# A change to a kernel

A Trainium2 kernel in raw Bass. Each change is traced through the code before it is run; then its result is given, and at the end why.

## The inputs

From the reference program:

~~~python
kernel_name = 'mk_conv_attn_hybrid_d4_conv_nchw512_r4_ca5826'
~~~

The reference program's inputs, by name, type and shape:

~~~text
x: float32 [4, 128, 16, 32]
L0_conv_w_qkv: float32 [128, 384]
L0_conv_b_qkv: float32 [384]
L0_conv_w_out: float32 [128, 128]
L0_conv_b_out: float32 [128]
L0_conv_gamma1: float32 [128]
L0_conv_beta1: float32 [128]
L0_conv_gamma2: float32 [128]
L0_conv_beta2: float32 [128]
L1_conv_Wq: float32 [192, 128]
L1_conv_Wk: float32 [192, 128]
L1_conv_Wv: float32 [128, 128]
L1_conv_Wout: float32 [128, 128]
L1_conv_bout: float32 [128]
L2_attn_in_proj_weight: float32 [384, 128]
L2_attn_in_proj_bias: float32 [384]
L2_attn_out_weight: float32 [128, 128]
L2_attn_out_bias: float32 [128]
L2_ffn_W1: float32 [512, 128]
L2_ffn_b1: float32 [512]
L2_ffn_W2: float32 [512, 512]
L2_ffn_b2: float32 [512]
L2_ffn_W3: float32 [128, 512]
L2_ffn_b3: float32 [128]
L3_attn_Wq: float32 [128, 128]
L3_attn_Wk: float32 [128, 128]
L3_attn_Wv: float32 [128, 128]
L3_attn_Wff1: float32 [128, 128]
L3_attn_bff1: float32 [128]
L3_attn_Wff2: float32 [128, 128]
L3_attn_bff2: float32 [128]
L3_ffn_gate_w: float32 [8, 128]
L3_ffn_base_w1: float32 [8, 256, 128]
L3_ffn_spline_w1: float32 [8, 256, 128, 8]
L3_ffn_scaler_w1: float32 [8, 256, 128]
L3_ffn_base_w2: float32 [8, 256, 128]
L3_ffn_spline_w2: float32 [8, 256, 128, 8]
L3_ffn_scaler_w2: float32 [8, 256, 128]
L3_ffn_base_w3: float32 [8, 128, 256]
L3_ffn_spline_w3: float32 [8, 128, 256, 8]
L3_ffn_scaler_w3: float32 [8, 128, 256]
~~~

## The kernel

This version passes the check below. Parts that the changes do not touch are left out, as marked.

~~~python
from contextlib import ExitStack
import numpy as np
import concourse.bass as bass
from concourse import mybir
F32 = mybir.dt.float32
BF16 = mybir.dt.bfloat16
F16 = mybir.dt.float16
ALU = mybir.AluOpType
ACT = mybir.ActivationFunctionType
AX = mybir.AxisListType
B = 4
C = 128
S = 512
# ... lines 14 to 19 left out
KH = HID // P
# ... lines 21 to 27 left out
STEPS = S - 1
DT = 1.0 / STEPS
# ... lines 30 to 32 left out
UN = 73
# ... lines 34 to 37 left out
class Signals:
    def __init__(self, nc, stage):
        self.nc, self.stage, self.sem, self.per, self.n = nc, stage, {}, {}, {}
    def add(self, **per):
        for name, k in per.items():
            self.sem[name] = self.nc.alloc_semaphore(name=f"{self.stage}_{name}")
            self.per[name], self.n[name] = k, 0
# ... lines 45 to 47 left out
    def seq(self, eng, ins, name, i=None):
        self.up(ins, name)
        self.wait(eng, name, self.n[name], i)
    def wait(self, eng, name, n, i=None):
        if i is None:
            if n > 0:
                eng.wait_ge(self.sem[name], n)
        elif self.per[name]:
            eng.wait_ge(self.sem[name], i * self.per[name] + n)
# ... lines 57 to 61 left out
    sg.up(pe.matmul(mean_ps, ones, src, start=True, stop=True), "ln_mean")
    sg.wait(pe, "ln_sq", k, i)
    sg.up(pe.matmul(var_ps, ones, sq, start=True, stop=True), "ln_var")
# ... lines 65 to 68 left out
    sg.up(act.activation(sd, var_ps, ACT.Sqrt, bias=eps), "ln_sd")
def layer_norm_dve(dve, sg, src, xc, sd, mean_ps, dst, k, i, gamma=None, beta=None):
# ... lines 71 to 79 left out
def inverse_root_act(act, sg, sd, var_ps, eps, var_sig, n, done):
    sg.wait(act, var_sig, n)
    sg.up(act.activation(sd, var_ps, ACT.Sqrt, bias=eps), done)
def global_attention(nc, t):
    UNITS, TASKS = HEADS * QT, 2 * B
    GROUPS = 4
    with ExitStack() as ctx:
        def sb(name, shape, dt=F32):
            return ctx.enter_context(nc.sbuf_tensor(name, shape, dt))
        def ps(name):
            return ctx.enter_context(nc.psum_tensor(name, [P, S], F32))
        sg = Signals(nc, "global")
        sg.add(ga_loads=0, ga_loads_sp=0, x_load=0, preset=0, zeros=0, zero_rows=0, ew_load=0, ew_scaled=0, ew_store=0,
               g_stats=0, g_mean=0, g_ps=0, g_means=0, g_dev=0, g_dev2=0, g_var_ps=0, g_sd=0, g_rsd=0, gx=0, small=0,
               n1_mean=0, n1_cent=0, n1_sq=0, n1_var=0, n1_sd=0, n1_rsd=0, n1_mul=0, xn=0,
               q_ps=0, k_ps=0, v_ps=0, qm=0, khat=0, vhat=0, a_ps=0, a_max=0, nm_ps=0, qhat=0, c_ps=0, prob=0, pv=0, o_copy=0,
               sum_ps=0, r_done=0, o_ps=0, o_norm=0, n2_mean=0, n2_cent=0, n2_sq=0, n2_var=0, n2_sd=0, n2_rsd=0, n2_mul=0, on=0,
               out_ps=0, x1_part=0, x1_done=0, x2_done=0, n3_mean=0, n3_cent=0, n3_sq=0, n3_var=0, n3_sd=0, n3_rsd=0, z_done=0)
# ... lines 98 to 104 left out
        rr, oT, on = sb("rr", [P, S]), sb("oT", [P, S]), sb("on", [P, S])
# ... lines 106 to 136 left out
        layer, batch = lambda n: n // B, lambda n: n % B
# ... lines 138 to 164 left out
        def project(n):
            l, b = layer(n), batch(n)
# ... lines 167 to 170 left out
        def _(pe):
# ... lines 172 to 186 left out
            def queries(n):
                x, wq, _, _, ready = project(n)
                sg.wait(pe, ready, batch(n) + 1)
                if n == 0:
                    sg.wait(pe, "n1_sd", B)
                else:
                    sg.wait(pe, "qhat", 2 * n - 2)
                    if n >= 3:
                        sg.wait(pe, "x1_part" if layer(n - 3) == 0 else "x2_done", batch(n - 3) + 1)
                if layer(n):
                    pe.matmul(pM[:], w1qe[:], emb[:], start=True, stop=False)
                sg.up(pe.matmul(pM[:], wq, x[:], start=not layer(n), stop=True), "q_ps")
            def keys(n):
                x, _, wk, _, _ = project(n)
                sg.wait(pe, "qm", 2 * n + 2)
                if layer(n):
                    pe.matmul(pM[:], w1ke[:], emb[:], start=True, stop=False)
                sg.up(pe.matmul(pM[:], wk, x[:], start=not layer(n), stop=True), "k_ps")
            def values(n):
                x, _, _, wv, _ = project(n)
                sg.wait(pe, "khat", 2 * n + 2)
                for j in range(QT):
                    o = pM[:, j * C:(j + 1) * C]
                    ins = pe.matmul(o, x[:, j * P:(j + 1) * P], wv, start=True, stop=bool(layer(n)))
                    if layer(n) == 0:
# ... lines 212 to 250 left out
            def finish(n, u):
                l, b = layer(n), batch(n)
# ... lines 253 to 319 left out
        def _(act):
# ... lines 321 to 330 left out
            def projected(n, name, dst, p):
                l, k = layer(n), 0 if name == "qm" else 2
# ... lines 333 to 360 left out
            for n in range(TASKS + 2):
                for u in range(UNITS):
                    if n >= 2:
                        if u == 1:
                            copy_o(n - 2, 1)
                        elif u == 13 and layer(n - 2) == 0:
                            sg.wait(act, "n2_cent", batch(n - 2) + 1)
                            sg.up(act.activation(sq[0][:], xc[0][:], ACT.Square), "n2_sq")
                        elif u == 16 and layer(n - 2) == 0:
# ... lines 370 to 388 left out
        def _(dve):
            def inverse(x, sig, n, done):
                sg.wait(dve, sig, n)
                sg.up(dve.reciprocal(x, x), done)
# ... lines 393 to 446 left out
            def finish(n, u):
                l, b = layer(n), batch(n)
# ... lines 449 to 468 left out
                    sg.up(dve.tensor_scalar(on[:], xc[0][:], cols[:, 5:6], cols[:, 6:7], ALU.mult, ALU.add), "on")
# ... lines 470 to 514 left out
def batch_attention(nc, t):
    with ExitStack() as ctx:
        def sb(name, shape, dt=F32):
            return ctx.enter_context(nc.sbuf_tensor(name, shape, dt))
        def ps(name):
            return ctx.enter_context(nc.psum_tensor(name, [P, S], F32))
        sg = Signals(nc, "batch")
        sg.add(ba_loads=0, zs_done=1, qkv_ps=B, qkv_done=B, ba_step=4 * B + 6, ba_shift=1, ba_exp=1, attn_done=B, ot_ps=1,
               ot_done=1, proj_ps=1, x3_done=1)
# ... lines 524 to 540 left out
                sg.up(sp.dma_start(dst, src), "ba_loads", 16)
        @block.tensor
        def _(pe):
            sg.wait(pe, "ba_loads", 16 * len(loads))
            with pe.Fori(0, QT) as i:
                sg.wait(pe, "zs_done", 1, i)
                for b in range(B):
                    if b >= 2:
                        sg.wait(pe, "qkv_done", b - 1, i)
                    pe.matmul(pq[b % 2][:, 0:3 * C], zs[:, b, :], w[:], start=True, stop=False)
                    sg.up(pe.matmul(pq[b % 2][:, 0:3 * C], one[:], brow[:], start=False, stop=True), "qkv_ps")
                for b in range(B):
                    sg.wait(pe, "attn_done", b + 1, i)
                    ins = pe.transpose(pt[:, b * P:(b + 1) * P], o[:, b, :], t.ident[:])
                sg.up(ins, "ot_ps")
                sg.wait(pe, "ot_done", 1, i)
                sg.up(pe.matmul(pp[:], wo[:], oT[:].rearrange("p b n -> p (b n)"), start=True, stop=True), "proj_ps")
        @block.scalar
        def _(act):
            with act.Fori(0, QT) as i:
                for b in range(B):
                    sg.wait(act, "qkv_ps", b + 1, i)
                    sg.up(act.activation(qkv[:, b, :], pq[b % 2][:, 0:3 * C], ACT.Copy), "qkv_done")
                sg.wait(act, "ba_shift", 1, i)
                sg.up(act.activation(sc[:], sc[:], ACT.Exp, scale=DH ** -0.5), "ba_exp")
                sg.wait(act, "ot_ps", 1, i)
                sg.up(act.activation(oT[:].rearrange("p b n -> p (b n)"), pt[:], ACT.Copy), "ot_done")
        @block.vector
        def _(dve):
            with dve.Fori(0, QT) as i:
                tile = lambda x: x[:, :, bass.ds(i * P, P)]
                sg.seq(dve, dve.tensor_scalar(zs[:], tile(t.z), 0.0, None, ALU.add), "zs_done", i)
                sg.wait(dve, "qkv_done", B, i)
                keys, values = qkv[:, :, C:2 * C], qkv[:, :, 2 * C:3 * C]
                cube = prod[:].rearrange("p (b c) -> p b c", b=B)
                for b in range(B):
                    query = qkv[:, b:b + 1, 0:C].to_broadcast([P, B, C])
                    sg.seq(dve, dve.tensor_tensor(cube, query, keys, ALU.mult), "ba_step", i)
                    sg.seq(dve, dve.tensor_reduce(sc[:, b].rearrange("p k h -> p (k h)"),
                                                  prod[:].rearrange("p (g d) -> p g d", d=DH), AX.X, ALU.add), "ba_step", i)
                bykey = sc[:].rearrange("p b k h -> p b h k")
                sg.seq(dve, dve.tensor_reduce(mx[:], bykey, AX.X, ALU.max), "ba_step", i)
                for b in range(B):
                    ins = dve.tensor_tensor(sc[:, b], sc[:, b], mx[:, b:b + 1, :].to_broadcast([P, B, HEADS]), ALU.subtract)
                    if b < B - 1:
                        sg.seq(dve, ins, "ba_step", i)
                sg.seq(dve, ins, "ba_shift", i)
                sg.wait(dve, "ba_exp", 1, i)
                sg.seq(dve, dve.tensor_reduce(rs[:], bykey, AX.X, ALU.add), "ba_step", i)
                sg.seq(dve, dve.reciprocal(rs[:], rs[:]), "ba_step", i)
                for b in range(B):
                    sg.seq(dve, dve.tensor_tensor(prod[:].rearrange("p (k h d) -> p k h d", k=B, h=HEADS),
                                                  values.rearrange("p k (h d) -> p k h d", d=DH),
                                                  sc[:, b].rearrange("p k (h o) -> p k h o", o=1).to_broadcast([P, B, HEADS, DH]),
                                                  ALU.mult), "ba_step", i)
                    sg.seq(dve, dve.tensor_reduce(o[:, b, :], prod[:].rearrange("p (k c) -> p c k", k=B), AX.X, ALU.add), "ba_step", i)
                    ob = o[:, b, :].rearrange("p (h d) -> p h d", d=DH)
                    sg.seq(dve, dve.tensor_tensor(ob, ob, rs[:, b, :].rearrange("p (h o) -> p h o", o=1).to_broadcast([P, HEADS, DH]),
                                                  ALU.mult), "attn_done", i)
                sg.wait(dve, "proj_ps", 1, i)
                sg.seq(dve, dve.scalar_tensor_tensor(out=tile(t.x3), in0=pp[:].rearrange("p (b n) -> p b n", b=B), scalar=bo[:, 0:1],
                                                     in1=tile(t.x2), op0=ALU.add, op1=ALU.add), "x3_done", i)
        for name in sg.per:
            if sg.per[name]:
                sg.check(name)
def flow(nc, t):
    NV = KH * B
    GROUPS = [(0, 1), (2, 3)]
    G = len(GROUPS)
    LIFT = 4096.0
    BLOCKS = [("h", 1, 1), ("h", 1, 2), ("h", 0, 2), ("h", 0, 1), ("h", 1, 0), ("l", 0, 3), ("h", 0, 0), ("l", 1, 0), ("l", 1, 1),
              ("l", 1, 2), ("l", 0, 0), ("h", 2, 0), ("h", 3, 1), ("l", 0, 1), ("h", 3, 0), ("h", 2, 1), ("l", 2, 0), ("l", 2, 1),
              ("l", 3, 0), ("l", 3, 1), ("l", 1, 3), ("l", 0, 2), ("l", 3, 2), ("h", 3, 2), ("h", 3, 3), ("l", 2, 3), ("l", 2, 2),
              ("h", 2, 2), ("l", 3, 3), ("h", 0, 3), ("h", 2, 3), ("h", 1, 3)]
    with ExitStack() as ctx:
        def sb(name, shape, dt=F32):
            return ctx.enter_context(nc.sbuf_tensor(name, shape, dt))
        sg = Signals(nc, "flow")
        sg.add(fl_loads=0, y_mm=0, y_step=0, y_act=0, w13_ps=0, w13_done=0, v_ps=0, prep=0, part=0, rest=0,
               ones_set=0, wm_ps=0, zeros=0, cleared=0, scales=0, large_set=0, k_ps=0, slope=0, states=0)
# ... lines 621 to 628 stand in the diff
        b1, b2, b3 = sb("b1", [P, KH]), sb("b2", [P, KH]), sb("b3", [P, 1])
        yc, ysq, ysd, y0, b3dt = sb("yc", [P, B]), sb("ysq", [P, B]), sb("ysd", [P, B]), sb("y0", [P, B]), sb("b3dt", [P, 1])
        wb3, hb = sb("wb3", [P, KH]), sb("hb", [P, NV])
        r, y1, b2s, zero = sb("r", [P, 4, NV]), sb("y1", [P, NV]), sb("b2s", [P, NV]), sb("zero", [P, B], F16)
        third, minus, twice, base = sb("third", [P, NV]), sb("minus", [P, NV]), sb("twice", [P, NV]), sb("base", [P, NV])
        wmax, wpow, winv, wdiag = sb("wmax", [P, 2]), sb("wpow", [2, 1]), sb("winv", [2, 1]), sb("wdiag", [2, 4])
        wscale, wup, unscale2, coefs = sb("wscale", [P, 2]), sb("wup", [P, 2]), sb("unscale2", [P, 1]), sb("coefs", [P, 3])
        wtop, large = sb("wtop", [P, 1]), sb("large", [P, 1], mybir.dt.int32)
        COEFS = [c * WLOW / WMAX for c in (DT / 2, DT, DT / 6)]
        H1, H2 = sb("H1", [P, NV, 3], F16), sb("H2", [P, NV, 3], F16)
        h1, h2 = sb("h1", [P, NV, 3]), sb("h2", [P, 4, NV, 3])
        L1, L2 = sb("L1", [P, NV, 3], F16), sb("L2", [P, NV, 3], F16)
        inner, outer, both = sb("inner", [P, NV]), sb("outer", [P, NV]), sb("both", [P, NV])
        hist = sb("hist_h", [P, KH, S, B])
        slope, Y, ones1 = sb("slope_d", [P, S, B]), sb("Y", [P, B, S]), sb("ones1", [P, S])
        raw = ExpertWeights(sb, "f")
        p1, p2 = (ctx.enter_context(nc.psum_tensor(n, [P, KH, S], F32)) for n in ("p1", "p2"))
        pw = [p1[:, n, :] for n in range(2)]
        py, pv = p2[:, 0, :], p2[:, 1, :]
        cols = lambda x, q: x[:, B * q[0]:B * q[-1] + B]
        mb = lambda x: x.rearrange("p (m b) -> p m b", b=B)
        flat = lambda x: x.rearrange("p n s -> p (n s)")
        sums = lambda x: x[:, :, 0:B]
        splits = [(w2f[:], lambda q: W2[:, q]), (w13f[:], lambda q: W13[:, q])]
        a = t.dram
        col = lambda ap: ap.rearrange("(p o) -> p o", o=1)
        loads = [(w1[:], a["ff_w1"]), (w3n[:], a["L2_ffn_W3"]), (w2f[:], a["ff_w2"]), (w3[:], a["ff_w3"]), (b1[:], a["ff_b1"]),
                 (b3[:], col(a["L2_ffn_b3"]))] + [(b2[:, m:m + 1], col(a["L2_ffn_b2"][P * m:P * m + P])) for m in range(KH)]
        block = ctx.enter_context(nc.Block())
        @block.sync
        def _(sp):
            for dst, src in loads:
                sg.up(sp.dma_start(dst, src), "fl_loads", 16)
            for e in range(STEPS // UN):
                raw.load(sp, t.dram, e, sg, "ew_load")
                sg.wait(sp, "ew_scaled", e + 1)
                raw.store(sp, t, e, sg, "ew_store")
                sg.wait(sp, "ew_store", 16 * ExpertWeights.STORES * (e + 1))
        @block.gpsimd
        def _(pool):
            sg.up(pool.memset(ones1[:], 1.0), "ones_set")
            sg.up(pool.memset(minus[:], -4.0 / 3.0), "ones_set")
            sg.up(pool.memset(hist[:, :, STEPS:S, :], 0.0), "ones_set")
            sg.up(pool.memset(zero[:], 0.0), "zeros")
            for x in (H1, H2):
                sg.up(pool.memset(x[:, :, 1], LIFT), "zeros")
                sg.up(pool.memset(x[:, :, 2], 0.0), "zeros")
            sg.up(pool.memset(h1[:, :, 1], 0.0), "zeros")
            sg.up(pool.memset(h1[:, :, 2], -1.0), "zeros")
            for e in range(4):
                sg.up(pool.memset(h2[:, e, :, 1], 0.0), "zeros")
# ... lines 680 to 710 stand in the diff
                terms = [(W[:, q, k, P * m:P * m + P], H[:, columns, 0]) for q in range(NP)] if part == "h" else [
                    (WD[:, k, P * m:P * m + P], L[:, columns, 1])]
                for n, (weights, x) in enumerate(terms):
                    ins = pe.matmul(out[:, m, 0:B], weights, x, start=False, stop=(left[m] == 0 and n == len(terms) - 1), skip_group_check=True)
                if owed and all(left[c] == 0 for c in owed[0]):
                    sg.up(ins, done)
                    owed.pop(0)
            assert not owed
        @block.tensor
        def _(pe):
            sg.wait(pe, "fl_loads", 16 * len(loads))
            sg.up(pe.matmul(py[:, 0:B], t.ones[:], t.x3[:, :, 0], start=True, stop=True), "y_mm")
            sg.wait(pe, "y_act", 1)
            sg.up(pe.matmul(py[:, 0:B], t.ones[:], ysq[:], start=True, stop=True), "y_mm")
            for k in range(KH):
                if k >= 2:
                    sg.wait(pe, "w13_done", k - 1)
                sg.up(pe.matmul(pw[k % 2], w3n[:, P * k:P * k + P], w1[:], start=True, stop=True), "w13_ps")
            sg.wait(pe, "y_step", 3)
            for m in range(KH):
                pe.matmul(pv[:, B * m:B * m + B], w1[:, P * m:P * m + P], y0[:], start=True, stop=True)
            for m in range(KH):
                ins = pe.matmul(pv[:, NV + m:NV + m + 1], w1[:, P * m:P * m + P], b3[:], start=True, stop=True)
            sg.up(ins, "v_ps")
            sg.wait(pe, "scales", 2)
            sg.up(pe.transpose(py[0:2, :P], wmax[:], t.ident[:]), "wm_ps")
            sg.wait(pe, "scales", 8)
            sg.up(pe.matmul(py[:, 0:4], t.ones[0:2, :], wdiag[:], start=True, stop=True), "wm_ps")
            sg.wait(pe, "rest", 2)
            sg.wait(pe, "zeros", 1)
            for x in (p1, p2):
                for m in range(KH):
# ... lines 743 to 754 stand in the diff
                if j >= 2:
                    sg.wait(pe, "slope", j - 1)
                for k in range(KH):
                    ins = pe.matmul(pw[j % 2], w3[:, k, :], hist[:, k, BLK * j:BLK * j + BLK, :].rearrange("p s b -> p (s b)"),
                                    start=(k == 0), stop=(k == KH - 1))
                sg.up(ins, "k_ps")
        @block.scalar
        def _(act):
            sg.wait(act, "y_step", 1)
            sg.up(act.activation(ysq[:], yc[:], ACT.Square), "y_act")
            sg.wait(act, "y_mm", 2)
            sg.up(act.activation(ysd[:], py[:, 0:B], ACT.Sqrt, bias=t.eps[:]), "y_act")
            for k in range(KH):
                sg.wait(act, "w13_ps", k + 1)
                sg.up(act.activation(w13f[:, k, :], pw[k % 2], ACT.Copy), "w13_done")
            sg.wait(act, "w13_done", KH)
            for q in range(NP):
                for n, (full, split) in enumerate(splits):
                    if q:
                        sg.wait(act, "rest", 2 * (q - 1) + n + 1)
                    elif n == 0:
                        sg.wait(act, "scales", 16)
                    sg.up(act.activation(split(q), full, ACT.Copy), "part")
            for n, (wd, whole) in enumerate(((W2D, W2), (W13D, W13))):
                sg.wait(act, "part", n + 1)
                sg.up(act.activation(wd[:], whole[:, 0], ACT.Copy, scale=1.0 / LIFT), "part")
# ... lines 781 to 798 stand in the diff
            is_large = act.value_load(large[0:1, 0:1], min_val=0, max_val=1)
            counted = dict(sg.n)
            with act.If(is_large == 0):
                steps(WLOW / WMAX, COEFS)
            sg.n.update(counted)
            with act.Else():
                steps(unscale2[:, 0:1], [coefs[:, n:n + 1] for n in range(3)])
        @block.vector
        def _(dve):
            sg.wait(dve, "y_mm", 1)
            sg.seq(dve, dve.tensor_tensor(yc[:], t.x3[:, :, 0], py[:, 0:B], ALU.subtract), "y_step")
            sg.wait(dve, "y_act", 2)
            sg.seq(dve, dve.reciprocal(ysd[:], ysd[:]), "y_step")
            sg.seq(dve, dve.tensor_tensor(y0[:], yc[:], ysd[:], ALU.mult), "y_step")
            sg.wait(dve, "v_ps", 1)
            wide = lambda x: x.rearrange("p (m o) -> p m o", o=1).to_broadcast([P, KH, B])
            sg.seq(dve, dve.tensor_copy(wb3[:], pv[:, NV:NV + KH]), "prep")
            sg.seq(dve, dve.tensor_scalar(b3dt[:], b3[:], DT, None, ALU.mult), "prep")
            sg.seq(dve, dve.tensor_tensor(mb(y1[:]), mb(pv[:, 0:NV]), wide(b1[:]), ALU.add), "prep")
            sg.seq(dve, dve.tensor_reduce(wmax[:, 0:1], w2f[:].rearrange("p k n -> p (k n)"), AX.X, ALU.max, apply_absolute_value=True), "scales")
            sg.wait(dve, "w13_done", KH)
            sg.seq(dve, dve.tensor_reduce(wmax[:, 1:2], w13f[:].rearrange("p k n -> p (k n)"), AX.X, ALU.max, apply_absolute_value=True), "scales")
            sg.wait(dve, "wm_ps", 1)
            sg.seq(dve, dve.tensor_reduce(wpow[:], py[0:2, 0:P], AX.X, ALU.max), "scales")
            sg.seq(dve, dve.tensor_scalar(wpow[:], wpow[:], WLOW, None, ALU.max), "scales")
            bits = lambda x: x.bitcast(mybir.dt.int32)
            sg.seq(dve, dve.tensor_scalar(bits(wpow[:]), bits(wpow[:]), 255 << 23, None, ALU.bitwise_and), "scales")
            sg.seq(dve, dve.tensor_scalar(bits(winv[:]), bits(wpow[:]), -1, 254 << 23, ALU.mult, ALU.add), "scales")
            for n, x in enumerate((wpow, winv)):
                sg.seq(dve, dve.tensor_scalar(wdiag[:, 2 * n:2 * n + 2], t.ident[0:2, 0:2], x[:, 0:1], None, ALU.mult), "scales")
            sg.wait(dve, "wm_ps", 2)
            sg.seq(dve, dve.tensor_reduce(wtop[:], py[:, 0:2], AX.X, ALU.max), "prep")
            sg.seq(dve, dve.tensor_scalar(large[:], wtop[:], WLOW / C, None, ALU.is_gt), "large_set")
            sg.seq(dve, dve.tensor_scalar(wscale[:], py[:, 2:4], C * WMAX, None, ALU.mult), "scales")
            sg.seq(dve, dve.tensor_scalar(wup[:], py[:, 2:4], C * WMAX, None, ALU.mult), "scales")
            sg.seq(dve, dve.tensor_scalar(unscale2[:], py[:, 0:1], C / WMAX, None, ALU.mult), "scales")
            for n, c in enumerate((DT / 2, DT, DT / 6)):
                sg.seq(dve, dve.tensor_scalar(coefs[:, n:n + 1], py[:, 1:2], C / WMAX * c, None, ALU.mult), "scales")
            sg.seq(dve, dve.tensor_scalar(mb(hb[:]), wide(wb3[:]), wup[:, 1:2], None, ALU.mult), "prep")
            sg.seq(dve, dve.tensor_scalar(mb(b2s[:]), wide(b2[:]), wup[:, 0:1], None, ALU.mult), "prep")
            for x, n in ((w2f[:], 0), (w13f[:], 1)):
                sg.seq(dve, dve.tensor_scalar(x, x, wscale[:, n:n + 1], None, ALU.mult), "scales")
            for q in range(NP - 1):
                for n, (full, split) in enumerate(splits):
                    sg.wait(dve, "part", 2 * q + n + 1)
# ... lines 844 to 868 stand in the diff
                            if w == 4:
                                dve.wait_ge(sg.sem["ew_load"], i * (16 * ExpertWeights.LOADS) + 16 * ExpertWeights.LOADS)
                            ins = raw.scale_half(dve, (w - 4) // 2, w % 2)
# ... lines 872 to 878 stand in the diff
                sg.wait(dve, "k_ps", j + 1)
                sg.seq(dve, dve.tensor_scalar(slope[:, BLK * j:BLK * j + BLK, :].rearrange("p s b -> p (s b)"), pw[j % 2],
                                              DT / 6, b3dt[:, 0:1], ALU.mult, ALU.add), "slope")
            sg.seq(dve, dve.tensor_copy(Y[:, :, 0], y0[:]), "states")
            for b in range(B):
                sg.seq(dve, dve.tensor_tensor_scan(Y[:, b, 1:S], ones1[:, 0:STEPS], slope[:, 0:STEPS, b], y0[:, b:b + 1],
                                                   ALU.mult, ALU.add), "states")
            sg.seq(dve, dve.tensor_tensor(t.x4[:], t.x3[:], Y[:], ALU.add), "states")
        for name in sg.per:
            if sg.per[name]:
                sg.check(name)
class ExpertWeights:
    LOADS, STORES, PARTS = 9, 2, 3 * NB + 2
    def __init__(self, sb, n):
        self.first, self.second = sb(f"raw12_{n}", [P, 2, NF, FF]), sb(f"raw3_{n}", [P, 2, NF, C])
        self.s12, self.s3 = sb(f"raw_s12_{n}", [P, 2, FF]), sb(f"raw_s3_{n}", [P, 2, C])
    def load(self, eng, dram, e, sg, loaded):
        first, second = self.first, self.second
        whole = lambda n: dram[n][e]
        halves = lambda n: whole(n).rearrange("p (k x) -> p k x", k=2)
        for w in range(2):
            sg.up(eng.dma_start(first[:, w, 0:NB, :].rearrange("p c o -> p (c o)"), whole(f"spline{w + 1}")), loaded, 16)
            sg.up(eng.dma_start(first[:, w, NB, :], whole(f"base{w + 1}")), loaded, 16)
            sg.up(eng.dma_start(self.s12[:, w, :], whole(f"scaler{w + 1}")), loaded, 16)
        sg.up(eng.dma_start(second[:, :, 0:NB, :].rearrange("p k c o -> p k (c o)"), halves("spline3")), loaded, 16)
        sg.up(eng.dma_start(second[:, :, NB, :], halves("base3")), loaded, 16)
        sg.up(eng.dma_start(self.s3[:], halves("scaler3")), loaded, 16)
    def scale(self, dve, n):
        first, second = self.first, self.second
        if n < 2 * NB:
            x = first[:, n % 2, n // 2, :]
            return dve.tensor_tensor(x, x, self.s12[:, n % 2, :], ALU.mult)
        if n < 3 * NB:
            x = second[:, :, n - 2 * NB, :]
            return dve.tensor_tensor(x, x, self.s3[:], ALU.mult)
        x = (first if n == 3 * NB else second)[:, :, NB, :]
        return dve.tensor_scalar(x, x, 0.5, None, ALU.mult)
    def scale_half(self, dve, n, k):
        first, second = self.first, self.second
        if n < 2 * NB:
            x = first[:, n % 2, n // 2, C * k:C * k + C]
            return dve.tensor_tensor(x, x, self.s12[:, n % 2, C * k:C * k + C], ALU.mult)
        if n < 3 * NB:
            x = second[:, k, n - 2 * NB, :]
            return dve.tensor_tensor(x, x, self.s3[:, k, :], ALU.mult)
        x = (first if n == 3 * NB else second)[:, k, NB, :]
        return dve.tensor_scalar(x, x, 0.5, None, ALU.mult)
    def store(self, eng, t, e, sg, stored):
        whole = lambda x: x[e]
        sg.up(eng.dma_start(whole(t.w12_scaled), self.first[:].rearrange("p w c o -> p (w c o)")), stored, 16)
        sg.up(eng.dma_start(whole(t.w3_scaled), self.second[:].rearrange("p k c o -> p (k c o)")), stored, 16)
def window_attention(nc, t):
    with ExitStack() as ctx:
        def sb(name, shape, dt=F32):
            return ctx.enter_context(nc.sbuf_tensor(name, shape, dt))
        def ps(name):
            return ctx.enter_context(nc.psum_tensor(name, [P, S], F32))
        R = DIL
        sg = Signals(nc, "window")
        sg.add(wa_loads=0, vzero=0, xb_done=1, dve_step=3, ln_mean=2, ln_var=2, ln_sq=2, ln_sd=2, ln_cent=2, ln_out=2,
               wq_ps=1, wk_ps=1, wv_ps=1, wq_done=1, wk_done=1, wv_done=1, wqm=HEADS, wscore=HEADS, wmask=HEADS, wmax=2 * HEADS,
               wprob=HEADS, wpadw=HEADS, wsum=3 * HEADS, wnorm=HEADS, wtrans=HEADS, wcopy=HEADS, wpv=HEADS, wo_done=1,
               f_ps=1, f_done=1, g_ps=1, g_done=1, x5_done=1, logit_ps=1, wa_end=3)
        xb, z, xc, sq, sd = (sb("w" + n, [P, S]) for n in ("xb", "z", "xc", "sq", "sd"))
        qT, kT, xa, f, g, x5, z5 = (sb("w" + n, [P, S]) for n in ("qT", "kT", "xa", "f", "g", "x5", "z5"))
        qm = [sb(f"wqm{n}", [P, S]) for n in range(2)]
        V = sb("wV", [P, R, HEADS * VW])
        sc = [sb(f"wsc{n}", [P, R, P]) for n in range(2)]
        PT = [sb(f"wPT{n}", [P, R, P]) for n in range(2)]
        m, padw, rs = ([sb(f"w{name}{n}", [P, R]) for n in range(2)] for name in ("m", "padw", "rs"))
        w = {n: sb("wa_" + n, [P, C]) for n in ("q", "k", "v", "f1", "f2")}
        bias, gate, band, pads = sb("wa_bias", [P, 2]), sb("wa_gate", [P, NE]), sb("wa_band", [P, P]), sb("wa_pads", [P, 2])
        pS, pT, pM = [ps("wpS0"), ps("wpS1")], [ps("wpT0"), ps("wpT1")], [ps(f"wpM{n}") for n in range(3)]
        pO = ps("wpO")
        a = t.dram
        col = lambda ap: ap.rearrange("(p o) -> p o", o=1)
        loads = [(w["q"][:], a["L3_attn_Wq"]), (w["k"][:], a["L3_attn_Wk"]), (w["v"][:], a["L3_attn_Wv"]), (w["f1"][:], a["L3_attn_Wff1"]),
                 (w["f2"][:], a["L3_attn_Wff2"]), (bias[:, 0:1], col(a["L3_attn_bff1"])), (bias[:, 1:2], col(a["L3_attn_bff2"])),
                 (gate[:], a["gate_t"]), (band[:], a["c_band"]), (pads[:], a["c_pads"])]
        res = lambda x, r: x[:, r:S:R]
# ... lines 959 to 1101 left out
def experts(nc, t, out_dram):
# ... lines 1103 to 1107 left out
    with ExitStack() as ctx:
        def sb(name, shape, dt=F32):
            return ctx.enter_context(nc.sbuf_tensor("e_" + name, shape, dt))
        def ps(name):
            return ctx.enter_context(nc.psum_tensor("e_" + name, [P, S], F32))
        sg = Signals(nc, "experts")
# ... lines 1114 to 1117 left out
        sem = sg.sem
# ... lines 1119 to 1357 left out
        def _(dve):
            done = [0]
            def step(ins):
                ins.then_inc(sem["route"], 1)
                done[0] += 1
                dve.wait_ge(sem["route"], done[0])
            wide = lambda x: x.rearrange("p (n o) -> p n o", o=1).to_broadcast([P, NT, NE])
            step(dve.tensor_reduce(gmx[:], lg, AX.X, ALU.max))
            step(dve.tensor_tensor(rank[:], lg, wide(gmx[:]), ALU.subtract))
            dve.wait_ge(sem["route_exp"], 1)
            step(dve.memset(rank[:], 0.0))
            for j in range(NE):
                one = lg[:, :, j:j + 1]
                step(dve.tensor_tensor(tmp[:, :, 0:j + 1], one.to_broadcast([P, NT, j + 1]), lg[:, :, 0:j + 1], ALU.is_gt))
                if j + 1 < NE:
                    step(dve.tensor_tensor(tmp[:, :, j + 1:NE], one.to_broadcast([P, NT, NE - 1 - j]), lg[:, :, j + 1:NE], ALU.is_ge))
                step(dve.tensor_tensor(rank[:], rank[:], tmp[:], ALU.add))
            step(dve.tensor_scalar(tmp[:], rank[:], 2.0, None, ALU.is_lt))
            dve.sem_inc(sem["picked"], 1)
            for j in range(2):
                step(dve.tensor_scalar(pick[:, j], rank[:], float(j), None, ALU.is_equal))
            step(dve.tensor_tensor(gt[:], gt[:], tmp[:], ALU.mult))
            step(dve.tensor_reduce(gmx[:], gt[:], AX.X, ALU.add))
            step(dve.reciprocal(gmx[:], gmx[:]))
            step(dve.tensor_tensor(gt[:], gt[:], wide(gmx[:]), ALU.mult))
            for j in range(2):
                step(dve.tensor_tensor(run[0][:], gt[:], pick[:, j], ALU.mult))
                step(dve.tensor_reduce(gate[:, j], run[0][:], AX.X, ALU.add))
            dve.wait_ge(sem["counted_ps"], 1)
            step(dve.tensor_scalar(cnt[:], pt[:, NT * NE:2 * NT * NE].rearrange("p (n e) -> p n e", e=NE), float(C), None, ALU.mult))
            step(dve.tensor_copy(run[0][:], cnt[:]))
            src = 0
            for by in (1, 2, 4, 8):
                dve.tensor_copy(run[1 - src][:, 0:by], run[src][:, 0:by])
                step(dve.tensor_tensor(run[1 - src][:, by:NT], run[src][:, by:NT], run[src][:, 0:NT - by], ALU.add))
                src = 1 - src
            total = run[src][:, NT - 1, :]
            step(dve.tensor_tensor(over[:], total.rearrange("p (e o) -> p e o", o=1).to_broadcast([P, NE, 8]),
                                   steps[:, 0:8].rearrange("p (o j) -> p o j", o=1).to_broadcast([P, NE, 8]), ALU.is_gt))
            step(dve.tensor_reduce(tiles_of[:], over[:], AX.X, ALU.add))
            step(dve.tensor_copy(ends[0][:], tiles_of[:]))
            at = 0
            for by in (1, 2, 4):
                dve.tensor_copy(ends[1 - at][:, 0:by], ends[at][:, 0:by])
                step(dve.tensor_tensor(ends[1 - at][:, by:NE], ends[at][:, by:NE], ends[at][:, 0:NE - by], ALU.add))
                at = 1 - at
            begins = ends[1 - at]
            step(dve.tensor_tensor(begins[:], ends[at][:], tiles_of[:], ALU.subtract))
            step(dve.tensor_tensor(later[:], begins[:].rearrange("p (o e) -> p o e", o=1).to_broadcast([P, NT_E, NE]),
                                   steps[:, 8:8 + NT_E].rearrange("p (n o) -> p n o", o=1).to_broadcast([P, NT_E, NE]), ALU.is_le))
            step(dve.tensor_reduce(expert_f[:], later[:], AX.X, ALU.add))
            step(dve.tensor_scalar(expert[:], expert_f[:], -1.0, None, ALU.add))
            step(dve.tensor_tensor(run[src][:], run[src][:], cnt[:], ALU.subtract))
            step(dve.scalar_tensor_tensor(out=run[src][:], in0=begins[:].rearrange("p (o e) -> p o e", o=1).to_broadcast([P, NT, NE]),
                                          scalar=float(TILE), in1=run[src][:], op0=ALU.mult, op1=ALU.add))
            step(dve.tensor_tensor(run[src][:], run[src][:], pt[:, 0:NT * NE].rearrange("p (n e) -> p n e", e=NE), ALU.add))
            for j in range(2):
                step(dve.tensor_tensor(run[1 - src][:], run[src][:], pick[:, j], ALU.mult))
                step(dve.tensor_reduce(slot_f[:, j], run[1 - src][:], AX.X, ALU.add))
            step(dve.tensor_copy(slots[:], slot_f[:].rearrange("p j n -> p (j n)")))
# ... lines 1418 to 1485 left out
            for n in range(NT):
                dve.wait_ge(sem[f"gathered{n // QT}"], 16 * 2 * QT)
                dve.tensor_scalar(mix[:, n, :], rows[0][:, n, :], gate[:, 0, n:n + 1], None, ALU.mult).then_inc(sem["route"], 1)
                done[0] += 1
                dve.wait_ge(sem["route"], done[0])
# ... lines 1491 to 1496 left out
def shape_constants():
    f = np.float32
    head = np.arange(C) // DH
    nf, nt, H, W = 16, 16, 16, 32
    ln = np.log2(np.maximum(np.arange(0, H * nf, dtype=f), f(1)))
    ln[0] = -2.0
    ln = (ln.reshape(H, nf).T * np.arange(1, nf + 1, dtype=f)[:, None]).astype(f)
    freq = np.stack([np.cos(ln), np.sin(ln)], axis=1).reshape(2 * nf, H)
    k = np.arange(0, nt, dtype=f) + f(0.5)
    xs = np.arange(0, nt * W, dtype=f).reshape(W, nt).T
    theta = (k[:, None] * xs / f(W * nt) * f(6.283185307179586)).astype(f)
    time = np.stack([np.cos(theta), np.sin(theta)], axis=1).reshape(2 * nt, W)
    emb = np.concatenate([np.repeat(freq, W, axis=1), np.tile(time, (1, H))], axis=0)
# ... lines 1510 to 1532 left out
def conv_attn_hybrid(nc, dram, out_dram):
    t = Stage()
    t.dram = dram
    with ExitStack() as ctx:
        def sb(name, shape):
            return ctx.enter_context(nc.sbuf_tensor(name, shape, F32))
# ... lines 1539 to 1550 left out
def laid_out(x):
# ... lines 1552 to 1561 left out
    for n in (1, 2):
        a[f"spline{n}"] = x[f"L3_ffn_spline_w{n}"].transpose(0, 2, 3, 1).reshape(NE, P, -1)
        a[f"base{n}"] = x[f"L3_ffn_base_w{n}"].transpose(0, 2, 1)
        a[f"scaler{n}"] = x[f"L3_ffn_scaler_w{n}"].transpose(0, 2, 1)
    for n in ("spline", "base", "scaler"):
# ... lines 1567 to 1582 left out
~~~

## The check

Each version is built for the chip and then run in the instruction-level simulator with its race detector on. The run must end, and the outputs must be finite and agree with the reference within bounds. A version can fail by a data race, a semaphore race, a deadlock, NaN or inf, wrong values, a read of memory that it has not written, or a refusal by the build. The simulator fills memory that was never written with NaN and refuses most reads of bytes that still belong to an earlier tile.

## Change 1, to the kernel above

~~~diff
--- before.py
+++ after.py
@@ -621,8 +621,11 @@
         sg.add(ew_load=0, ew_scaled=1, ew_store=0)
         step = dict(u1=4 * G, h1=8 * G, lo1=4 * G, u2=4 * G, h2=8 * G, lo2=4 * G, copied=4, seed1=4, seed2=4, base=6, hsum=3, hist=1)
         sg.add(**{name: UN * k for name, k in step.items()})
-        def wait(eng, name, n, w, i):
-            sg.wait(eng, name, w * step[name] + n, i)
+        sg.add(ready=0, turned=0)
+        def wait(eng, name, n, w):
+            sg.wait(eng, name, w * step[name] + n)
+        def turn(eng):
+            eng.wait_ge(sg.sem["ready"], 2)
         w1, w3n, w2f, w13f, w3 = sb("w1", [P, HID]), sb("w3n", [P, HID]), sb("w2f", [P, KH, HID]), sb("w13f", [P, KH, HID]), sb("w3", [P, KH, C])
         W2, W13 = sb("W2", [P, NP, KH, HID], F16), sb("W13", [P, NP, KH, HID], F16)
         W2D, W13D = sb("W2D", [P, KH, HID], F16), sb("W13D", [P, KH, HID], F16)
@@ -680,31 +683,39 @@
                 sg.up(pool.memset(h2[:, e, :, 2], -1.0), "zeros")
             sg.wait(pool, "ones_set", 3)
             with pool.Fori(0, STEPS // UN) as i:
+                turn(pool)
                 for w in range(UN):
-                    wait(pool, "copied", 1, w, i)
-                    sg.seq(pool, pool.tensor_tensor(third[:], r[:, 3, :], minus[:], ALU.mult), "base", i)
-                    sg.seq(pool, pool.tensor_tensor(third[:], third[:], r[:, 3, :], ALU.add), "base", i)
-                    sg.seq(pool, pool.tensor_tensor(third[:], third[:], hb[:], ALU.add), "base", i)
-                    wait(pool, "copied", 3, w, i)
-                    sg.seq(pool, pool.tensor_tensor(twice[:], r[:, 1, :], r[:, 1, :], ALU.add), "base", i)
-                    sg.seq(pool, pool.tensor_tensor(twice[:], twice[:], r[:, 0, :], ALU.add), "base", i)
+                    wait(pool, "copied", 1, w)
+                    sg.seq(pool, pool.tensor_tensor(third[:], r[:, 3, :], minus[:], ALU.mult), "base")
+                    sg.seq(pool, pool.tensor_tensor(third[:], third[:], r[:, 3, :], ALU.add), "base")
+                    sg.seq(pool, pool.tensor_tensor(third[:], third[:], hb[:], ALU.add), "base")
+                    wait(pool, "copied", 3, w)
+                    sg.seq(pool, pool.tensor_tensor(twice[:], r[:, 1, :], r[:, 1, :], ALU.add), "base")
+                    sg.seq(pool, pool.tensor_tensor(twice[:], twice[:], r[:, 0, :], ALU.add), "base")
                     sg.up(pool.tensor_tensor(base[:], twice[:], third[:], ALU.add), "base")
-                    wait(pool, "h2", 6 * G, w, i)
-                    sg.seq(pool, pool.tensor_tensor(inner[:], h2[:, 1, :, 0], h2[:, 2, :, 0], ALU.add), "hsum", i)
-                    wait(pool, "h2", 8 * G, w, i)
-                    sg.seq(pool, pool.tensor_tensor(outer[:], h2[:, 0, :, 0], h2[:, 3, :, 0], ALU.add), "hsum", i)
-                    sg.seq(pool, pool.tensor_tensor(both[:], inner[:], outer[:], ALU.add), "hsum", i)
+                    wait(pool, "h2", 6 * G, w)
+                    sg.seq(pool, pool.tensor_tensor(inner[:], h2[:, 1, :, 0], h2[:, 2, :, 0], ALU.add), "hsum")
+                    wait(pool, "h2", 8 * G, w)
+                    sg.seq(pool, pool.tensor_tensor(outer[:], h2[:, 0, :, 0], h2[:, 3, :, 0], ALU.add), "hsum")
+                    sg.seq(pool, pool.tensor_tensor(both[:], inner[:], outer[:], ALU.add), "hsum")
                     sg.up(pool.tensor_tensor(hist[:, :, bass.ds(UN * i + w, 1), :].rearrange("p m o b -> p m (o b)"), mb(both[:]),
                                              mb(inner[:]), ALU.add), "hist")
-        def product(pe, i, w, e, out, W, WD, H, L, high, low, done):
+                for name in step:
+                    pool.wait_ge(sg.sem[name], UN * step[name])
+                pool.drain()
+                for name in [*step, "ready"]:
+                    pool.sem_clear(sg.sem[name])
+                pool.drain().then_inc(sg.sem["ready"], 2)
+                pool.drain().then_inc(sg.sem["turned"], 1)
+        def product(pe, w, e, out, W, WD, H, L, high, low, done):
             left, owed, high_in, low_in = [2 * KH] * KH, list(GROUPS), 0, 0
             for part, k, m in BLOCKS:
                 group = next(n for n, q in enumerate(GROUPS) if k in q) + 1
                 if part == "h" and group > high_in:
-                    wait(pe, high, 2 * (G * e + group) - 1, w, i)
+                    wait(pe, high, 2 * (G * e + group) - 1, w)
                     high_in = group
                 if part == "l" and group > low_in:
-                    wait(pe, low, G * e + group, w, i)
+                    wait(pe, low, G * e + group, w)
                     low_in = group
                 left[m] -= 1
                 columns = slice(B * k, B * k + B)
@@ -743,12 +754,12 @@
                     ins = pe.matmul(x[:, m, 0:B], W2[:, 0, m, 0:P], zero[:], start=True, stop=True)
                 sg.up(ins, "cleared")
             with pe.Fori(0, STEPS // UN) as i:
+                turn(pe)
                 for w in range(UN):
                     for e in range(4):
-                        product(pe, i, w, e, p2, W2, W2D, H1, L1, "h1", "lo1", "u2")
-                        product(pe, i, w, e, p1, W13, W13D, H2, L2, "h2", "lo2", "u1")
-            pe.wait_ge(sg.sem["hist"], STEPS)
-            pe.wait_ge(sg.sem["lo2"], STEPS * step["lo2"])
+                        product(pe, w, e, p2, W2, W2D, H1, L1, "h1", "lo1", "u2")
+                        product(pe, w, e, p1, W13, W13D, H2, L2, "h2", "lo2", "u1")
+            pe.wait_ge(sg.sem["turned"], STEPS // UN)
             sg.wait(pe, "ones_set", 3)
             BLK = S // 4
             for j in range(4):
@@ -781,18 +792,19 @@
             sg.wait(act, "zeros", 5 + 2 + 8)
             def steps(scale, factor):
                 with act.Fori(0, STEPS // UN) as i:
+                    turn(act)
                     for w in range(UN):
                         for e, c in enumerate((2, 0, 0, 1)):
-                            wait(act, "seed2", e + 1, w, i)
+                            wait(act, "seed2", e, w)
                             for n, q in enumerate(GROUPS):
-                                wait(act, "u1", G * e + n + 1, w, i)
+                                wait(act, "u1", G * (e - 1) + n + 1, w)
                                 for x in (H1, h1):
                                     sg.up(act.activation(mb(cols(x[:, :, 0], q)), sums(p1[:, q[0]:q[-1] + 1]), ACT.Tanh, scale=factor[c]), "h1")
                             if e == 0:
-                                wait(act, "hsum", 0, w, i)
-                            wait(act, "seed1", e + 1, w, i)
+                                wait(act, "hsum", 0, w)
+                            wait(act, "seed1", e + 1, w)
                             for n, q in enumerate(GROUPS):
-                                wait(act, "u2", G * e + n + 1, w, i)
+                                wait(act, "u2", G * e + n + 1, w)
                                 for x in (H2[:, :, 0], h2[:, e, :, 0]):
                                     sg.up(act.activation(mb(cols(x, q)), sums(p2[:, q[0]:q[-1] + 1]), ACT.Tanh, scale=scale), "h2")
             sg.wait(act, "large_set", 1)
@@ -844,25 +856,25 @@
                     sg.seq(dve, dve.tensor_tensor(full, full, split(q), ALU.subtract), "rest")
             sg.wait(dve, "part", 2 * NP)
             sg.wait(dve, "cleared", 2)
-            dve.tensor_scalar(sums(p1), mb(y1[:]), wup[:, 1:2], 6.0 / DT, ALU.mult, ALU.mult).then_inc(sg.sem["u1"], G)
-            dve.tensor_copy(sums(p2), mb(b2s[:])).then_inc(sg.sem["seed2"], 1)
-            dve.wait_ge(sg.sem["u1"], G)
+            dve.tensor_scalar(sums(p1), mb(y1[:]), wup[:, 1:2], 6.0 / DT, ALU.mult, ALU.mult).then_inc(sg.sem["ready"], 1)
+            dve.tensor_copy(sums(p2), mb(b2s[:])).then_inc(sg.sem["ready"], 1)
             sg.wait(dve, "zeros", 5 + 2 + 8)
-            def low(H, h, L, layer, e, n, w, i):
-                wait(dve, f"h{layer}", 2 * (G * e + n + 1), w, i)
+            def low(H, h, L, layer, e, n, w):
+                wait(dve, f"h{layer}", 2 * (G * e + n + 1), w)
                 sg.up(dve.tensor_tensor_scan(flat(cols(L, GROUPS[n])), flat(cols(H, GROUPS[n])), flat(cols(h, GROUPS[n])), -1.0, ALU.mult, ALU.add), f"lo{layer}")
             with dve.Fori(0, STEPS // UN) as i:
+                turn(dve)
                 for w in range(UN):
                     for e in range(4):
                         for n in range(G):
-                            low(H1, h1, L1, 1, e, n, w, i)
+                            low(H1, h1, L1, 1, e, n, w)
                         before = r[:, (e + 3) % 4, :]
                         sg.up(dve.tensor_copy(mb(before), sums(p1)), "copied")
-                        wait(dve, "copied", e + 1, w, i)
+                        wait(dve, "copied", e + 1, w)
                         if e < 3:
                             seed = dve.scalar_tensor_tensor(out=sums(p1), in0=mb(r[:, 3, :]), scalar=(1.0 / 3.0, 1.0 / 3.0, 1.0 / 6.0)[e], in1=mb(hb[:]), op0=ALU.mult, op1=ALU.add)
                         else:
-                            wait(dve, "base", 6, w, i)
+                            wait(dve, "base", 6, w)
                             seed = dve.scalar_tensor_tensor(out=sums(p1), in0=mb(r[:, 2, :]), scalar=2.0, in1=mb(base[:]), op0=ALU.mult, op1=ALU.add)
                         sg.up(seed, "seed1")
                         if e == 1 and 4 <= w < 4 + 2 * ExpertWeights.PARTS:
@@ -872,7 +884,7 @@
                             if w == 3 + 2 * ExpertWeights.PARTS:
                                 sg.up(ins, "ew_scaled")
                         for n in range(G):
-                            low(H2, h2[:, e], L2, 2, e, n, w, i)
+                            low(H2, h2[:, e], L2, 2, e, n, w)
                         sg.up(dve.tensor_copy(sums(p2), mb(b2s[:])), "seed2")
             BLK = S // 4
             for j in range(4):
~~~

### Trace

1. The hunks, in order.
 - Setup: new semaphores `ready` and `turned`. The local `wait` loses `i`. `turn(eng)` waits for `ready` to reach 2.
 - Pool loop: `turn(pool)`, waits without `i`. A new tail waits for every step semaphore, drains, clears them and `ready`, then drains with `ready` +2 and `turned` +1.
 - `product`: loses `i`.
 - PE loop: `turn(pe)`; the waits on `hist` and `lo2` after it become one on `turned`.
 - Scalar loop: `turn(act)`; the `seed2` threshold goes from e+1 to e, and the `u1` threshold from G*e+n+1 to G*(e-1)+n+1.
 - Vector: the two initial PSUM writes (p1, p2) now raise `ready` by 1 each instead of `u1` by G and `seed2` by 1, and the wait on `u1` goes. `turn(dve)` is added, and `i` is dropped.

2. Counts inside one trip. G=2, UN=73, and STEPS=511 gives 7 trips. Per trip the totals are u1 = 73*8 = 584, h1 = 73*16 = 1168, seed2 = 73*4 = 292, hist = 73. `sg.seq(..., "base")` without `i` waits for `self.n["base"]`, a build-time count that runs from 1 to 438 over the unrolled body. That fits a semaphore that begins each trip at 0.

3. Shifted scalar thresholds. At w=0, e=0, `wait(act, "seed2", e, w)` is n=0 and `u1` is 2*(-1)+1 = -1 or 0. `if n > 0` then emits no wait. At w=0, e=1 the values are seed2>=1 and u1>=1, 2: the first copy of `b2s` and the first u1 product. At w=1, e=0 they are seed2>=4 and u1>=7, 8, which are the ends of step 0. At w=72, e=3 they are seed2>=291 and u1>=581, 582. These match the producers, since the initial seeds no longer count. The only guard on the first read of p1 in a trip is therefore `turn(act)`.

4. First entry. `ready` is 0, and the two vector writes each add 1 on completion. All four compute loops wait for 2, so p1 and p2 hold their seeds before the scalar engine reads p1. The removed wait `dve.wait_ge(sg.sem["u1"], G)` is replaced for the vector engine by its own `turn(dve)`. The first trip starts correctly.

5. Is every wait of a trip over before the pool clears? PE's last product ends with the u1 increment, and its waits come earlier. The scalar engine's last waits precede its last h2 activations. The vector engine's last wait precedes the final lo2 and seed2 increments. Reaching all totals thus implies those waits have passed. This closes for waits inside the same trip.

6. Do the waits of the next trip come after the clear? Only `turn` can order them. `ready` is 2 from the start and is lowered only here:
 `for name in [*step, "ready"]:`
 ` pool.sem_clear(sg.sem[name])`
This runs after `pool.wait_ge(sg.sem[name], UN * step[name])` for every name. The question is whether an engine can reach its second `turn` while `ready` is still the old 2.

7. Scalar engine at the end of trip 0, w=72, e=3. Its last two activations write H2[:, :, 0] and h2[:, 3, :, 0] for group 2, making h2 = 1168. No further instruction stands in the body. The loop returns to `eng.wait_ge(sg.sem["ready"], 2)`. For the pool to have cleared by then, it needs u1 = 584, lo2 = 584, seed2 = 292, hsum = 219 and hist = 73. The last of each depends on that final h2:
 - lo2 comes from a scan gated by h2.
 - The final PE blocks need lo2 and h2 of group 2.
 - The pool's `outer`, `both` and hist follow `wait(pool, "h2", 8 * G, w)`.
 So `ready` is still 2, and nothing makes the scalar engine wait for it to fall. The Fori blocks are per engine, and the printed code holds no barrier. The Trainium skill's overview states that engines have their own instruction streams and synchronize only through semaphores.

8. What follows in trip 1, w=0, e=0. By step 3 there is no wait on seed2 or u1, so the next scalar instruction is the Tanh reading `sums(p1[:, 0:2])` and writing H1. At that time PE is in the last product of trip 0, `product(pe, w, e, p1, W13, W13D, H2, L2, "h2", "lo2", "u1")`, which accumulates into p1 in all four banks. Its group 1 blocks could start after the first h2 activation of group 1; its group 2 blocks start only after the scalar engine's last activations, so they cannot have finished. (l,1,0), say, adds to bank 0 after lo2. The old u1 threshold with i*584 held exactly this read back; nothing does now.

9. Correctness of the overlap claim. p1[:, 0] receives (h,0,0), (l,1,0), (l,0,0), (h,3,0), (h,2,0), (l,2,0), (l,3,0). Blocks with k=2 and 3 need h2 of group 2 and its low part, both produced after or from the scalar engine's last instructions. The read in step 8 has no edge to those writes. The Trainium skill's PSUM page says a TensorE write and a ScalarE read on one bank and quadrant at once raise a collision, so this is a PSUM conflict as well as an unordered pair.

10. The other engines. PE at its second `turn` also sees 2 if it arrives before the clear, and its first wait, h1>=1, is met by the stale 1168. The vector engine likewise passes `low`, waiting for h1>=2 against 1168. The scalar engine's early h1 increments are also unordered with the pool's `sem_clear` of h1 and could be erased. That semaphore race is real, but the clear executes only after u1 and hist complete, later than the read of p1.

11. The tail. `pe.wait_ge(sg.sem["turned"], STEPS // UN)` is 7, and `turned` is never cleared. Had the trips been separated, it would cover hist and lo2, since both are waited on before each +1. The ew_load and ew_scaled waits keep their trip indices. No fault there.

12. Weighing. The restart gate is a level that stays at 2 for the whole trip, so it cannot hold an early engine. On every plausible schedule the scalar engine passes it at the end of trip 0 and reads p1 while PE accumulates there. The unordered clears form a second fault, met later; wrong values or a hang would follow if the run continued. Forecast: the race detector stops on a data race over p1 in PSUM, with a semaphore race as the nearest alternative.

Verdict before the run: it fails with a data race (chance of passing: 4 in 100).

### Result

The version failed with a semaphore race.

~~~text
SemaphoreRace: Activation (I-36718) waits for semaphore $134 flow_ready >= 2 but is not ordered after Pool (I-6237) (cleared it to 0), which can make it false again: on hardware the wait may pass before that, after it, or never.
~~~

## Trying a fix

Steps 6 and 7 found it. The message's Activation wait for `flow_ready >= 2` is `turn(act)`, and Pool's clear to 0 is `pool.sem_clear`. `ready` needs a never-cleared count whose threshold rises by 2 each trip, in all four `turn` calls.

~~~diff
--- before.py
+++ after.py
@@ -625,6 +625,6 @@
         def wait(eng, name, n, w):
             sg.wait(eng, name, w * step[name] + n)
-        def turn(eng):
-            eng.wait_ge(sg.sem["ready"], 2)
+        def turn(eng, i):
+            eng.wait_ge(sg.sem["ready"], i * 2 + 2)
         w1, w3n, w2f, w13f, w3 = sb("w1", [P, HID]), sb("w3n", [P, HID]), sb("w2f", [P, KH, HID]), sb("w13f", [P, KH, HID]), sb("w3", [P, KH, C])
         W2, W13 = sb("W2", [P, NP, KH, HID], F16), sb("W13", [P, NP, KH, HID], F16)
@@ -684,5 +684,5 @@
             sg.wait(pool, "ones_set", 3)
             with pool.Fori(0, STEPS // UN) as i:
-                turn(pool)
+                turn(pool, i)
                 for w in range(UN):
                     wait(pool, "copied", 1, w)
@@ -704,5 +704,5 @@
                     pool.wait_ge(sg.sem[name], UN * step[name])
                 pool.drain()
-                for name in [*step, "ready"]:
+                for name in step:
                     pool.sem_clear(sg.sem[name])
                 pool.drain().then_inc(sg.sem["ready"], 2)
@@ -755,5 +755,5 @@
                 sg.up(ins, "cleared")
             with pe.Fori(0, STEPS // UN) as i:
-                turn(pe)
+                turn(pe, i)
                 for w in range(UN):
                     for e in range(4):
@@ -793,5 +793,5 @@
             def steps(scale, factor):
                 with act.Fori(0, STEPS // UN) as i:
-                    turn(act)
+                    turn(act, i)
                     for w in range(UN):
                         for e, c in enumerate((2, 0, 0, 1)):
@@ -864,5 +864,5 @@
                 sg.up(dve.tensor_tensor_scan(flat(cols(L, GROUPS[n])), flat(cols(H, GROUPS[n])), flat(cols(h, GROUPS[n])), -1.0, ALU.mult, ALU.add), f"lo{layer}")
             with dve.Fori(0, STEPS // UN) as i:
-                turn(dve)
+                turn(dve, i)
                 for w in range(UN):
                     for e in range(4):
~~~

Trip i now waits for 2 + 2 * i. Pool supplies each further 2 only after all totals and clears, so later waits, increments and the read of `p1` follow the reset, while every old wait precedes an increment that Pool counts. `ready` ends at 16. The remaining risk is a detector rule about clearing the twelve step semaphores, or a fault after the first trip that the early stop hid. Chance of passing: 87 in 100.

The patched version passed the check.

The pass confirms the order of waits and clears over the trips; the patched version was not run on a chip. The patch cures the fault and adds no stricter order than the reset needs. It gives up one part of the change: `ready` is no longer reset, so the `turn` threshold depends on `i` again. The waits inside a trip keep their build-time counts. The hunks were only tested together.

## Why change 1 failed

A wait that a clear can make false again must be ordered before that clear, or after it and satisfied by a later increment. The message gives the case of a wait that is not ordered after the clear; the old waits of the patched version, which come before the clears and passed, bear out the other half. Before the change nothing in the loop was cleared: each wait used a rising count, `i * self.per[name] + n`. On a chip an early passage could read p1 while PE accumulates there, and the Trainium skill's PSUM page gives a collision error for that.

The trace in hindsight. Steps 6 and 7 reached the cause; the ranking in steps 10 and 12 went wrong. Step 10 says "the clear executes only after u1 and hist complete, later than the read of p1", and step 12 makes the data race come first. That assumed an order in which the accesses would execute, which the printed code does not establish. The words "later than the read of p1" are unsupported: no edge orders that read before the clears. Step 10 also put its weight on the clear of h1, although the `turn` wait and the clear of `ready` are already a semaphore race. Ranking by root would have put that pair first, with the p1 race as its consequence.

The p1 race and the unordered clear of h1 are the other faults that the trace found. No run reports them, and the patched version has neither, since each `turn` after the first holds until Pool has seen u1 = 584 for the trip before and cleared the step semaphores.

Step 9 lists seven blocks for p1[:, 0] and omits ("h", 1, 0); there are eight. The conclusion stands without it. Step 8 says that the group 2 blocks "cannot have finished", and step 12 speaks of "every plausible schedule"; both are too strong, since no edge sets the order either way. The same holds for "So `ready` is still 2" in step 7: that is sure only until the last h2 increment, and nothing orders the scalar engine's `turn` before the clear. Step 8 is also wrong that the group 2 blocks start only after the last activations: the high blocks wait for h2 = 1167, so they may start after the write of `H2` and before the last activation has finished.

To carry over. When a loop gate is a semaphore level that one engine clears at the end of a trip, check that every engine's next wait on it is ordered after that clear; if not, count the wait and clear themselves as a semaphore race, beside the data races that follow from it.
